# A change to a kernel

A Trainium2 kernel in raw Bass. Each change is traced through the code before it is run; then its result is given, and at the end why.

## The inputs

From the reference program:

~~~python
kernel_name = 'mk_decoder_postln_d1_seqx_r4_c090d8'
~~~

The reference program's inputs, by name, type and shape:

~~~text
x: float32 [4, 512, 512]
ctx_2048: float32 [4, 64, 512]
L0_attn_Wq: float32 [512, 512]
L0_attn_Wk: float32 [512, 512]
L0_attn_Wv: float32 [512, 512]
L0_attn_Wo: float32 [512, 512]
L0_xattn_ln_w: float32 [512]
L0_xattn_ln_b: float32 [512]
L0_xattn_wq: float32 [2048, 512]
L0_xattn_wq_scale: float32 []
L0_xattn_q_in_scale: float32 [512]
L0_xattn_wqx: float32 [2048, 512]
L0_xattn_wqx_scale: float32 []
L0_xattn_qx_in_scale: float32 [512]
L0_xattn_wk: float32 [1024, 512]
L0_xattn_wk_scale: float32 []
L0_xattn_k_in_scale: float32 [512]
L0_xattn_wv: float32 [1024, 512]
L0_xattn_wv_scale: float32 []
L0_xattn_v_in_scale: float32 [512]
L0_xattn_w_kv_x: float32 [2048, 512]
L0_xattn_qln_w: float32 [128]
L0_xattn_qln_b: float32 [128]
L0_xattn_kln_w: float32 [128]
L0_xattn_kln_b: float32 [128]
L0_xattn_qxln_w: float32 [128]
L0_xattn_qxln_b: float32 [128]
L0_xattn_kxln_w: float32 [128]
L0_xattn_kxln_b: float32 [128]
L0_xattn_wproj: float32 [512, 4096]
L0_xattn_proj_w_scale: float32 []
L0_xattn_proj_in_scale: float32 []
L0_xattn_proj_smooth: float32 [4096]
L0_ffn_w_gate_up: float32 [4096, 512]
L0_ffn_w_down: float32 [512, 2048]
~~~

## The kernel

This version passes the check below. Parts that the changes do not touch are left out, as marked.

~~~python
from contextlib import ExitStack
import concourse.bass as bass
from concourse import mybir
F32 = mybir.dt.float32
F16 = mybir.dt.float16
BF16 = mybir.dt.bfloat16
U16 = mybir.dt.uint16
ALU = mybir.AluOpType
ACT = mybir.ActivationFunctionType
AX = mybir.AxisListType
RADD = bass.bass_isa.ReduceOp.add
RMAX = bass.bass_isa.ReduceOp.max
P = 128
NB = 4
S = 512
D = 512
KT = D // P
ST = S // P
NG = 8
SC = 64
# ... lines 21 to 27 left out
Q, QX, K, V = range(4)
WCOL = {Q: (0, 256), QX: (256, 512), K: (512, 640), V: (640, 768)}
# ... lines 30 to 41 left out
    def sync(self):
        self.eng.wait_ge(self.sem, self.base + self.n)
# ... lines 44 to 49 left out
def build(nc, a, out):
    ctx = ExitStack()
    with ctx:
        def sem(name):
            return ctx.enter_context(nc.semaphore(name))
        def sb(stack, name, shape, dt=F32):
            return stack.enter_context(nc.sbuf_tensor(name, shape, dt))
        bank = [ctx.enter_context(nc.psum_tensor(f"bank{i}", [P, 512], F32)) for i in range(8)]
        S0, S1, T0, T1, OB, P0, P1, MB = bank
        SB_, TB_ = [S0, S1], [T0, T1]
        MBh = MB[:, :].bitcast(BF16)
        x1 = sb(ctx, "x1", [P, NB * ST, D])
        identf = sb(ctx, "identf", [P, P])
        identb = sb(ctx, "identb", [P, P], BF16)
        lnc = sb(ctx, "lnc", [P, 2, KT])
        insc = sb(ctx, "insc", [P, 4, KT])
        rinsc = sb(ctx, "rinsc", [P, 4, KT])
        srel = sb(ctx, "srel", [P, 4, KT])
        smax = sb(ctx, "smax", [P, 4])
        smaxp = sb(ctx, "smaxp", [P, 4])
        rsmax = sb(ctx, "rsmax", [P, 4])
        hln = sb(ctx, "hln", [P, 8])
        hlk = sb(ctx, "hlk", [P, 1])
        hlq = sb(ctx, "hlq", [P, 4])
        scal = sb(ctx, "scal", [P, 6])
        gain = sb(ctx, "gain", [P, 6])
        gain2 = sb(ctx, "gain2", [P, 6])
        vgain = sb(ctx, "vgain", [P, 1])
        pscale = sb(ctx, "pscale", [P, 1])
        cst = sb(ctx, "cst", [P, 6, 8])
        CEPS, CPOW = cst[:, 2, 0:6], cst[:, 4, 0:6]
        asum = sb(ctx, "asum", [P, NB, 2])
        asum1 = sb(ctx, "asum1", [P, NB, 2])
        asum2 = sb(ctx, "asum2", [P, 2])
# ... lines 84 to 89 stand in the diff
        rstd = sb(ctx, "rstd", [P, ST])
        yb0 = sb(ctx, "yb0", [P, D], BF16)
        yb = sb(ctx, "yb", [P, D], BF16)
        ymag = sb(ctx, "ymag", [P, D], BF16)
        yck = sb(ctx, "yck", [P, D], BF16)
        ysum = sb(ctx, "ysum", [P, D])
        stageAB = ExitStack()
        XQ = sb(stageAB, "XQ", [P, 4, KT, NB * S], BF16)
        stA = ExitStack()
        Wq, Wk, Wv, Wo = (sb(stA, f"W{c}", [P, KT, D]) for c in "qkvo")
        xT = sb(stA, "xT", [P, 2, KT, S])
        qm = sb(stA, "qm", [P, ST, D])
        kA = sb(stA, "kA", [P, ST, D])
        vT = sb(stA, "vT", [P, KT, S])
        pA = sb(stA, "pA", [P, KT, D])
        xn = sb(stA, "xn", [P, ST, D])
        xL = sb(stA, "xL", [P, KT, S])
# ... lines 107 to 112 left out
        stB = ExitStack()
        wst = sb(stB, "wst", [P, KT, NW])
        wh = sb(stB, "wh", [P, KT, NW], F16)
        wl = sb(stB, "wl", [P, KT, NW], F16)
        wpst = sb(stB, "wpst", [P, 4, D])
        wp = sb(stB, "wp", [P, 4, D], BF16)
        wkx = sb(stB, "wkx", [P, KT, 256])
        cT = sb(stB, "cT", [P, KT, NB * SC])
        rsmn = sb(stB, "rsmn", [P, D])
        rsm = sb(stB, "rsm", [P, D])
        raw = sb(stB, "raw", [P, D])
        nq = sb(stB, "nq", [P, 2, D])
        KV = sb(stB, "KV", [P, 2, ST, 256])
        kn = sb(stB, "kn", [P, ST, P])
        KVX = sb(stB, "KVX", [SC, 2, 256])
        kxn = sb(stB, "kxn", [SC, P])
        qT = sb(stB, "qT", [P, 4, S])
        kT = sb(stB, "kT", [P, S])
        kxT = sb(stB, "kxT", [P, SC])
        pr = sb(stB, "pr", [P, 2, S])
# ... lines 133 to 143 stand in the diff
        xmx = sb(stB, "xmx", [P, 2, ST])
        on = sb(stB, "on", [P, D])
        cq = sb(stB, "cq", [P, 2, D], BF16)
        cqT = sb(stB, "cqT", [P, 4, P], BF16)
        wa = sb(stB, "wa", [P, (W1 + W2)])
        stB.close()
        stageAB.close()
        stC = ExitStack()
        wch = sb(stC, "wch", [P, NCH, F])
        wgu = sb(stC, "wgu", [P, KT, 2 * F], BF16)
        wdn = sb(stC, "wdn", [P, FT, D], BF16)
        y = sb(stC, "y", [P, D])
        xi = sb(stC, "xi", [P, D])
        xib = sb(stC, "xib", [P, D], BF16)
        xiT = sb(stC, "xiT", [P, 2, KT, P], BF16)
        hs = sb(stC, "hs", [P, 2, D])
# ... lines 160 to 173 left out
        names = """small_loaded x_loaded w_loadedq w_loadedk w_loadedv w_loadedo ctx_loaded gain_stored gain_loaded
            wst_loaded wkx_loaded wpst_loaded
            consts_set ident_set insc_ready hlq_ready insc_max smax_ready gain_rows
            dve_own act_own pool_own
            qA_made kA_made sA_made vA_made mA_made yA_made xA_turned
            qA_out kA_out pA_exp vA_out mA_out xA_out
            maxA_ready pA_scaled yA_added varA_ready rstdA_ready xn_ready xq_ready
            scores_made proj_q_made proj_kv_made kvx_made av_made pt_made qt_made kt_made kxt_made
            xs_made pxt_made ct_made out_made
            max_ready exp_done raw_out kv_out kvx_out qt_out kt_out kxt_out ct_out pt_out pxt_out xexp_done
            bn_ready stats_ready nq_ready xs_sub xs_sum norm_done yck_ready cq_ready acc_done
            wh_ready wl_ready wp_ready rsm_ready
# ... lines 186 to 192 left out
        block = ctx.enter_context(nc.Block())
# ... lines 194 to 201 left out
        def _(sp):
            def load_xT(b, slot):
                sp.dma_start(xT[:, slot], a["xT"][b].rearrange("(k p) n -> p k n", p=P)).then_inc(xt_loaded[slot], 16)
            load_xT(0, 0)
            sp.dma_start(Wq[:], ktile(a["Wq"])).then_inc(s["w_loadedq"], 16)
            sp.dma_start(Wk[:], ktile(a["Wk"])).then_inc(s["w_loadedk"], 16)
            sp.dma_start(Wv[:], ktile(a["Wv"])).then_inc(s["w_loadedv"], 16)
            for dst, name in ((lnc[:], "lnc"), (insc[:], "insc"), (hln[:], "hln"), (scal[:], "scal"), (sm8[:], "smooth")):
                sp.dma_start(dst, a[name]).then_inc(s["small_loaded"], 16)
            sp.dma_start(Wo[:], ktile(a["Wo"])).then_inc(s["w_loadedo"], 16)
            for b in range(NB):
                sp.dma_start(x1[:, b * ST:(b + 1) * ST], a["x"][b].rearrange("(t p) n -> p t n", p=P)).then_inc(s["x_loaded"], 16)
            load_xT(1, 1)
            for b in range(2, NB):
                sp.wait_ge(s["vA_made"], ST * (b - 1))
                load_xT(b, b % 2)
# ... lines 218 to 231 stand in the diff
                sp.dma_start(wkx[:], a["wkvx"][g].rearrange("(k p) n -> p k n", p=P)).then_inc(s["wkx_loaded"], 16)
                if not first:
                    sp.wait_ge(s["wp_ready"], g)
                sp.dma_start(wpst[:], a["wproj"][g].rearrange("(k p) n -> p k n", p=P)).then_inc(s["wpst_loaded"], 16)
                if not first:
                    sp.wait_ge(s["rsm_ready"], g)
                sp.dma_start(rsmn[:], scratch[g].partition_broadcast(P)).then_inc(s["gain_loaded"], 16)
            abs1 = a["wgu"].rearrange("(n r) (c w) -> n (r c) w", n=TT, w=W1)
            abs2 = a["wdn"].rearrange("(n r) (c w) -> n (r c) w", n=TT, w=W2)
            def load_abs(n, first=False):
                if not first:
                    sp.wait_ge(s["abs_made"], n)
# ... lines 244 to 249 stand in the diff
                load_group(g, False, False)
                for b in range(NB):
                    load_abs(g * NB + (b - 1))
            load_abs(TT - 1)
            sp.wait_ge(s["proj_kv_made"], 4 * TT)
            for c in range(12):
                if c >= NCH:
                    sp.wait_ge(s["tern_int"], c - NCH + 1)
                dst = wch[:, c % NCH, :]
                if c < 8:
                    src = ktile(a["wgu"])[:, c // 2, (c % 2) * F:(c % 2 + 1) * F]
                else:
                    src = ktile(a["wdn"])[:, (c - 8) * 4:(c - 7) * 4, :]
                    dst = dst.rearrange("p (k n) -> p k n", k=4)
                sp.dma_start(dst, src).then_inc(chunk_loaded[c % NCH], 16)
            ov = out.rearrange("b (t p) n -> (b t) p n", p=P)
            sp.wait_ge(s["yo_ready"], 1)
            sp.dma_start(ov[0], yo[:, 0]).then_inc(out_stored[0], 16)
            sp.wait_ge(s["yo_ready"], 2)
            sp.dma_start(ov[1], yo[:, 1]).then_inc(out_stored[1], 16)
            with sp.Fori(1, NB * ST // 2) as t2:
                for par in range(2):
                    sp.wait_ge(s["yo_ready"], t2 * 2 + (par + 1))
                    sp.dma_start(ov[t2 * 2 + par], yo[:, par]).then_inc(out_stored[par], 16)
            for par in range(2):
                sp.wait_ge(out_stored[par], 16 * NB * ST // 2)
        @block.tensor
        def _(pe):
# ... lines 278 to 282 left out
            def turn_xn(b):
                for k in range(KT):
# ... lines 285 to 287 left out
                    for t in range(ST):
                        ins = nc.tensor.transpose(bank[4 + k][:, t * P:(t + 1) * P], xn[:, t, k * P:(k + 1) * P], identf[:])
                    ins.then_inc(s["xA_turned"], 1)
            def stage_a(b, slot, first):
# ... lines 292 to 306 left out
                for e in range(KT):
                    if not first:
                        pe.wait_ge(s["xA_out"], KT * b + (e + 1 - KT))
# ... lines 310 to 323 left out
            pe.wait_ge(s["ident_set"], 2)
# ... lines 325 to 327 left out
            def proj(n, j, b):
                for c in (Q, QX, K, V):
                    lo, hi = WCOL[c]
                    dst = P0[:, lo:hi] if c in (Q, QX) else P1[:, lo - 512:hi - 512]
                    if c == K:
# ... lines 333 to 339 left out
                    if c == QX:
                        ins.then_inc(s["proj_q_made"], 1)
                ins.then_inc(s["proj_kv_made"], 1)
            def kvx(n, b):
                for k in range(KT):
                    ins = mm(P1[0:SC, 0:256], cT[:, k, b * SC:(b + 1) * SC], wkx[:, k, :], start=(k == 0), stop=(k == KT - 1))
                ins.then_inc(s["kvx_made"], 1)
            def turn_q(n, j):
                pe.wait_ge(s["nq_ready"], 4 * n + j + 1)
                for h in range(4):
                    ins = nc.tensor.transpose(MB[:, h * P:(h + 1) * P], nq[:, j % 2, h * P:(h + 1) * P], identf[:])
                ins.then_inc(s["qt_made"], 1)
            def turn_k(n):
                pe.wait_ge(s["nq_ready"], 4 * n + 4)
                for t in range(ST):
                    ins = nc.tensor.transpose(MB[:, t * P:(t + 1) * P], kn[:, t, :], identf[:])
                ins.then_inc(s["kt_made"], 1)
            def turn_kx(n):
                pe.wait_ge(s["ident_set"], 2)
                pe.wait_ge(s["kt_out"], n + 1)
                nc.tensor.transpose(MB[:, 0:SC], kxn[:, :], identf[0:SC, 0:SC]).then_inc(s["kxt_made"], 1)
            def av(T, st, par, n):
                pe.wait_ge(s["pt_out"], 2 * T + 2)
                pe.wait_ge(s["norm_done"], T) if not (isinstance(T, int) and T == 0) else None
                if st == 0:
                    pe.wait_ge(s["pxt_out"], 2 * n + 2)
                for h in range(2):
                    for t in range(ST):
                        mm(OB[:, h * P:(h + 1) * P], prT[:, st % 2, h, t, :], KV[:, par, t, P:2 * P], start=(t == 0), stop=(t == ST - 1))
                for h in range(2):
                    ins = mm(OB[:, (2 + h) * P:(3 + h) * P], pxT[:, h, st, :], KVX[:, par, P:2 * P], start=True, stop=True)
                ins.then_inc(s["av_made"], 1)
            def turn_c(T, par):
                pe.wait_ge(s["cq_ready"], T + 1)
                for c in range(4):
                    ins = nc.tensor.transpose(MBh[:, c * P:(c + 1) * P], cq[:, par, c * P:(c + 1) * P], identb[:])
                ins.then_inc(s["ct_made"], 1)
            def project_out(T):
                pe.wait_ge(s["ct_out"], T + 1)
                for c in range(4):
                    ins = mm(P0[:, :], cqT[:, c, :], wp[:, c, :], start=(c == 0), stop=(c == 3))
# ... lines 381 to 392 stand in the diff
                proj(0, j, 0)
                if j:
                    if j > 1:
                        pe.wait_ge(s["qt_out"], j - 1)
                    turn_q(0, j - 1)
            pe.wait_ge(s["qt_out"], 3)
            turn_k(0)
            turn_kx(0)
            def pair(g, b, first, last):
                n = 4 * g + b
                nxt = not (last and b == 3)
                for st in range(ST):
                    T = 4 * n + st
                    lead = 4 * b + st if first else 99
                    if st == 0:
                        pe.wait_ge(s["kt_out"], n + 1)
                        pe.wait_ge(s["qt_out"], 4 * n + 3)
                    for h in range(2):
                        if lead >= 1:
                            pe.wait_ge(s["exp_done"], 2 * T + (h - 1))
                        if st == 3 and h == 0:
                            pe.wait_ge(s["qt_out"], 4 * n + 4)
                        mm(SB_[h][:], qT[:, h, st * P:(st + 1) * P], kT[:, :], start=True, stop=True).then_inc(s["scores_made"], 1)
                    def next_proj():
                        if lead >= 3:
                            pe.wait_ge(s["acc_done"], T - 2)
                        pe.wait_ge(s["raw_out"], 4 * n + 4 + st)
# ... lines 420 to 434 stand in the diff
                        if st == 0:
                            pe.wait_ge(s["kxt_out"], n + 1)
                        elif st == 1:
                            pe.wait_ge(s["xs_sub"], n + 1)
                        elif nxt:
                            pe.wait_ge(s["qt_out"], 4 * n + 4 + st - 1)
                        else:
                            pe.wait_ge(s["ct_out"], T - 2)
                        turn_c(T - 2, st % 2)
                    if nxt and st in (1, 2):
                        next_proj()
                    for h in range(2):
                        pe.wait_ge(s["exp_done"], 2 * T + h + 1)
                        if st == 1:
                            pe.wait_ge(s["pxt_out"], 2 * n + h + 1)
                        elif lead >= 1:
                            pe.wait_ge(s["pt_out"], 2 * T + (h - 1))
                        for t in range(ST):
                            ins = nc.tensor.transpose(TB_[h][:, t * P:(t + 1) * P], pr[:, h, t * P:(t + 1) * P], identf[:])
                        ins.then_inc(s["pt_made"], 1)
                        if h == 0 and (st == 0 or nxt):
                            if lead >= 2:
                                pe.wait_ge(s["ct_out"], T - 1)
                            elif st == 0:
                                pe.wait_ge(s["kxt_out"], n + 1)
                            elif st == 1:
                                pe.wait_ge(s["xs_sub"], n + 1)
                            if st == 0:
# ... lines 463 to 471 stand in the diff
                        if b == 0 and st == 2 and not first:
                            pe.wait_ge(s["wp_ready"], g + 1)
                        if lead >= 3 and (st == 0 or not nxt):
                            pe.wait_ge(s["acc_done"], T - 2)
                        pe.wait_ge(s["raw_out"], 4 * n + 4 + (st + 1 if nxt and st else 0))
                        project_out(T - 2)
                    if st == 0:
                        pe.wait_ge(s["qt_out"], 4 * n + 4)
                        pe.wait_ge(s["kxt_out"], n + 1)
                        for h in range(2):
                            for t in range(ST):
                                ins = mm(MB[:, (h * ST + t) * SC:(h * ST + t + 1) * SC], qT[:, 2 + h, t * P:(t + 1) * P], kxT[:, :], start=True, stop=True)
                        ins.then_inc(s["xs_made"], 1)
                        if nxt:
# ... lines 486 to 498 stand in the diff
                pair(0, b, True, False)
            with pe.Fori(1, NG - 1) as g:
                for b in range(NB):
                    pair(g, b, False, False)
            for b in range(NB):
                pair(NG - 1, b, False, True)
            LT = 4 * TT
            pe.wait_ge(s["ct_out"], LT - 2)
            turn_c(LT - 2, 0)
            av(LT - 1, 3, (NB - 1) % 2, TT - 1)
            pe.wait_ge(s["acc_done"], LT - 2)
            project_out(LT - 2)
            turn_c(LT - 1, 1)
            pe.wait_ge(s["acc_done"], LT - 1)
            project_out(LT - 1)
# ... lines 514 to 559 left out
            def two_tiles(t0, first, last):
                for par in range(2):
                    t = t0 + par
                    if not (last and par == 1):
                        gate_up(t + 1, 1 - par, False)
                    down(t, first and par == 0, None if last else par)
# ... lines 566 to 570 left out
        def _(act):
            act_f = nc.scalar.activation
            def copy(dst, src):
                return act_f(dst, src, ACT.Copy)
            def x_out(b):
                for k in range(KT):
                    act.wait_ge(s["xA_turned"], KT * b + k + 1)
                    if b:
                        act.wait_ge(s["xq_ready"], KT * b + (k + 1 - KT))
                    act_f(xL[:, k, :], bank[4 + k][:], ACT.Identity, bias=lnc[:, 1, k:k + 1], scale=lnc[:, 0, k:k + 1]).then_inc(s["xA_out"], 1)
            act.wait_ge(s["small_loaded"], 16 * 5)
            for b in range(NB):
                for i in range(ST):
                    act.wait_ge(s["qA_made"], ST * b + i + 1)
                    copy(qm[:, i, :], bank[i][:]).then_inc(s["qA_out"], 1)
                if b:
                    x_out(b - 1)
                for i in range(ST):
                    act.wait_ge(s["kA_made"], ST * b + i + 1)
                    copy(kA[:, i, :], bank[i][:]).then_inc(s["kA_out"], 1)
                for e in range(KT):
                    act.wait_ge(s["maxA_ready"], KT * b + e + 1)
                    act_f(pA[:, e, :], bank[4 + e][:], ACT.Exp, bias=mxA[:, e:e + 1], scale=0.25, accum_out=suA[:, e:e + 1]).then_inc(s["pA_exp"], 1)
                for f in range(KT):
                    act.wait_ge(s["vA_made"], KT * b + f + 1)
                    copy(vT[:, f, :], bank[f][:]).then_inc(s["vA_out"], 1)
                for f in range(KT):
# ... lines 598 to 611 stand in the diff
                    ins = copy(wp[:, c, :], wpst[:, c, :])
                ins.then_inc(s["wp_ready"], 1)
            def raw_kv(n, j, par):
                act.wait_ge(s["proj_q_made"], 4 * n + j + 1)
                if not (isinstance(n, int) and 4 * n + j == 0):
                    act.wait_ge(s["nq_ready"], 4 * n + j)
                copy(raw[:, :], P0[:, :]).then_inc(s["raw_out"], 1)
                act.wait_ge(s["proj_kv_made"], 4 * n + j + 1)
                copy(KV[:, par, j, :], P1[:, 0:256]).then_inc(s["kv_out"], 1)
            def kvx_out(n, par):
                act.wait_ge(s["kvx_made"], n + 1)
                copy(KVX[:, par, :], P1[0:SC, 0:256]).then_inc(s["kvx_out"], 1)
            def qt_out(n, j):
                act.wait_ge(s["qt_made"], 4 * n + j + 1)
                for c in range(2):
                    ins = act_f(qT[:, 2 * c:2 * c + 2, j * P:(j + 1) * P], MB[:, c * 256:(c + 1) * 256].rearrange("p (h s) -> p h s", h=2),
                                ACT.Identity, scale=hlq[:, 2 * c:2 * c + 1], bias=hlq[:, 2 * c + 1:2 * c + 2])
                ins.then_inc(s["qt_out"], 1)
            def kt_out(n):
                act.wait_ge(s["kt_made"], n + 1)
                act_f(kT[:, :], MB[:, :], ACT.Identity, scale=hlk[:, 0:1], bias=hln[:, 3:4]).then_inc(s["kt_out"], 1)
            def kxt_out(n):
# ... lines 634 to 642 stand in the diff
                if j:
                    qt_out(0, j - 1)
            kt_out(0)
            kxt_out(0)
            rows_proj(0)
            def sum_abs(g, b, n, first):
                act.wait_ge(s["abs_loaded"], 32 * n + 32)
                if b == 0 and not first:
                    act.wait_ge(s["abs_added"], g)
                act_f(wa[:, 0:W1], wa[:, 0:W1], ACT.Abs, accum_out=asum[:, b, 0:1])
                act_f(wa[:, W1:W1 + W2], wa[:, W1:W1 + W2], ACT.Abs, accum_out=asum[:, b, 1:2]).then_inc(s["abs_made"], 1)
            def ct_out(T):
                act.wait_ge(s["ct_made"], T + 1)
                copy(cqT[:, :, :], MBh[:, 0:512].rearrange("p (c s) -> p c s", c=4)).then_inc(s["ct_out"], 1)
            def pair(g, b, first, last):
                n = 4 * g + b
                nxt = not (last and b == 3)
                for st in range(ST):
                    T = 4 * n + st
                    lead = 4 * b + st if first else 99
                    for h in range(2):
                        act.wait_ge(s["max_ready"], 2 * T + h + 1)
                        if lead >= 1:
                            act.wait_ge(s["pt_made"], 2 * T + (h - 1))
# ... lines 667 to 676 stand in the diff
                        raw_kv(n + 1, st, (b + 1) % 2)
                    for h in range(2):
                        act.wait_ge(s["pt_made"], 2 * T + h + 1)
                        if h == 0 and lead >= 2:
                            act.wait_ge(s["av_made"], T - 1)
                        copy(prT[:, st % 2, h].rearrange("p t s -> p (t s)"), TB_[h][:]).then_inc(s["pt_out"], 1)
                        if h == 0:
                            if st == 0:
# ... lines 685 to 708 stand in the diff
                for b in range(NB):
                    pair(g, b, False, False)
            for b in range(NB):
                pair(NG - 1, b, False, True)
            LT = 4 * TT
            ct_out(LT - 2)
            ct_out(LT - 1)
            NT = NB * ST
            def xt_out(t, par):
                act.wait_ge(s["xit_made"], t + 1)
                copy(xiT[:, par, :, :], MBh[:, 0:512].rearrange("p (c s) -> p c s", c=4)).then_inc(s["xit_out"], 1)
            def xi_out(t, par):
                act.wait_ge(s["xi_added"], t + 1)
                if par or not (isinstance(t, int) and t == 0):
                    act.wait_ge(s["xit_made"], t)
                act_f(xib[:], xi[:], ACT.Copy, bias=-INT_ROUND).then_inc(s["xi_made"], 1)
# ... lines 725 to 734 left out
            def h_out(t, first):
                for u in range(2):
# ... lines 737 to 739 left out
                    copy(hT[:, 8 * u:8 * u + 8, :], bank[4 + u][:, :].bitcast(BF16).rearrange("p (c s) -> p c s", c=8)).then_inc(s["ht_out"], 1)
# ... lines 741 to 749 left out
            def two_tiles(t0, first, last):
                for par in range(2):
                    t = t0 + par
                    f = first and par == 0
                    more = not (last and par == 1)
                    for j in range(4):
                        hb_out(t, j, f)
                    for j in range(4):
                        if more:
                            silu(t + 1, 1 - par, j)
                        if j == 2 and not last:
                            xi_out(t + 2, par)
                    h_out(t, f)
                    if not last:
# ... lines 764 to 769 left out
        def _(dve):
# ... lines 771 to 798 left out
            ins.then_inc(s["insc_ready"], 1)
            for slot, c in ((0, Q), (1, Q), (2, QX), (3, QX), (4, K)):
                own.do(v.tensor_tensor(gain[:, slot:slot + 1], scal[:, c:c + 1], smax[:, c:c + 1], ALU.mult))
            own.do(v.memset(gain[:, 5:6], 1.0))
            own.do(v.tensor_tensor(vgain[:], scal[:, V:V + 1], smax[:, V:V + 1], ALU.mult))
# ... lines 804 to 812 left out
            def quant_x(b, k):
                dve.wait_ge(s["xA_out"], KT * b + k + 1)
                for c in range(4):
                    fp8_round(xL[:, k, :], rinsc[:, c, k:k + 1], XQ[:, c, k, b * S:(b + 1) * S],
                              s["xq_ready"] if c == 3 else None)
# ... lines 818 to 833 left out
            for b in range(NB):
                if b:
                    quant_x(b - 1, 0)
                    quant_x(b - 1, 1)
                for e in range(KT):
                    dve.wait_ge(s["sA_made"], KT * b + e + 1)
                    own.do(v.tensor_reduce(riA[:, e:e + 1], bank[4 + e][:], AX.X, ALU.max))
                    own.sync()
                    v.tensor_scalar(mxA[:, e:e + 1], riA[:, e:e + 1], -0.25, None, ALU.mult).then_inc(s["maxA_ready"], 1)
                for e in range(KT):
                    dve.wait_ge(s["pA_exp"], KT * b + e + 1)
                    own.do(v.reciprocal(riA[:, e:e + 1], suA[:, e:e + 1]))
                    own.sync()
                    v.tensor_scalar(pA[:, e, :], pA[:, e, :], riA[:, e:e + 1], None, ALU.mult).then_inc(s["pA_scaled"], 1)
                if b:
                    quant_x(b - 1, 2)
                    quant_x(b - 1, 3)
                for i in range(ST):
                    dve.wait_ge(s["yA_made"], ST * b + i + 1)
                    v.tensor_tensor(x1[:, b * ST + i, :], bank[i][:], x1[:, b * ST + i, :], ALU.add).then_inc(s["yA_added"], 1)
                dve.wait_ge(s["yA_added"], ST * b + ST)
# ... lines 855 to 870 stand in the diff
                    v.bn_stats(bnB[:, h, :], raw[:, h * P:(h + 1) * P])
                dve.wait_ge(s["kv_out"], 4 * n + j + 1)
                ins = v.bn_stats(bnB[:, 4, :], KV[:, par, j, 0:P])
                if j == 0:
                    dve.wait_ge(s["kvx_out"], n + 1)
                    ins = v.bn_stats(bnB[0:SC, 5, :], KVX[:, par, 0:P])
                own.do(ins)
                own.sync()
                v.memset(pad[:], 0.0)
                for h in range(6 if j == 0 else 5):
                    rows = SC if h == 5 else P
                    ins = v.bn_aggr(mvB[0:rows, h, :], bnB[0:rows, h, :])
                ins.then_inc(s["bn_ready"], 1)
            def head_norm(n, j, par):
                dve.wait_ge(s["stats_ready"], 4 * n + j + 1)
                if j == 0:
                    v.tensor_scalar(kxn[:, :], KVX[:, par, 0:P], mvB[0:SC, 5, 0:1], rdev[0:SC, 5:6], ALU.subtract, ALU.mult)
                v.tensor_scalar(kn[:, j, :], KV[:, par, j, 0:P], mvB[:, 4, 0:1], rdev[:, 4:5], ALU.subtract, ALU.mult)
                for h in range(4):
                    ins = v.tensor_scalar(nq[:, j % 2, h * P:(h + 1) * P], raw[:, h * P:(h + 1) * P], mvB[:, h, 0:1], rdev[:, h:h + 1],
                                          ALU.subtract, ALU.mult)
                ins.then_inc(s["nq_ready"], 1)
# ... lines 893 to 900 left out
                dve.wait_ge(s["norm_done"], T + 1)
                if later:
                    dve.wait_ge(s["cq_ready"], T)
                own.do(v.tensor_scalar(yb[:], on[:], FP8_MAX, -FP8_MAX, ALU.min, ALU.max))
                own.sync()
                own.do(v.tensor_scalar(ymag[:].bitcast(U16), yb[:].bitcast(U16), 0x7F80, None, ALU.bitwise_and))
                own.sync()
                v.tensor_scalar(yck[:], ymag[:], FP8_TINY, FP8_ROUND, ALU.max, ALU.mult).then_inc(s["yck_ready"], 1)
            def accumulate(T, slot):
                dve.wait_ge(s["out_made"], T + 1)
                v.scalar_tensor_tensor(out=x1[:, slot, :], in0=P0[:, :], scalar=pscale[:, 0:1], in1=x1[:, slot, :],
                                       op0=ALU.mult, op1=ALU.add).then_inc(s["acc_done"], 1)
            def take_gains(g):
                dve.wait_ge(s["gain_loaded"], 16 * g + 16)
                v.tensor_copy(rsm[:], rsmn[:]).then_inc(s["rsm_ready"], 1)
            dve.wait_ge(s["yA_made"], ST * NB)
# ... lines 917 to 928 stand in the diff
                for st in range(ST):
                    T = 4 * n + st
                    lead = 4 * b + st if first else 99
                    if lead >= 3 and st != 1:
                        accumulate(T - 3, (4 * b + st - 3) % 16)
                    for h in range(2):
                        dve.wait_ge(s["scores_made"], 2 * T + h + 1)
                        v.tensor_reduce(nmx[:, st, h:h + 1], SB_[h][:], AX.X, ALU.max, negate=True).then_inc(s["max_ready"], 1)
                    if nxt and 1 <= st:
                        head_norm(n + 1, st - 1, (b + 1) % 2)
                    if nxt and st == 3:
                        head_stats(n + 1, 3, (b + 1) % 2)
                        head_norm(n + 1, 3, (b + 1) % 2)
                    if lead >= 1:
                        attention_rows(T - 1, (st - 1) % 4, lead > 1)
                    if nxt and st in (1, 2):
                        head_stats(n + 1, st, (b + 1) % 2)
                    if b == 0 and st == 0 and not first:
                        dve.wait_ge(s["norm_done"], T)
# ... lines 948 to 953 stand in the diff
                        own.sync()
                        v.tensor_tensor(px[:].rearrange("p h t s -> p (h t) s"), MB[:, :].rearrange("p (u s) -> p u s", s=SC),
                                        xmx[:].rearrange("p h t -> p (h t)").unsqueeze(2).to_broadcast([P, 2 * ST, SC]),
# ... lines 957 to 970 stand in the diff
                own.enter(g - 1, PER_GROUP)
                for b in range(NB):
                    pair(g, b, False, False)
            own.leave(NG - 2)
            for b in range(NB):
                pair(NG - 1, b, False, True)
            LT = 4 * TT
            dve.wait_ge(s["abs_added"], NG)
            v.tensor_reduce(asum2[:], asum1[:].rearrange("p b w -> p w b"), AX.X, ALU.add).then_inc(s["abs_ready"], 1)
            accumulate(LT - 3, 13)
            attention_rows(LT - 1, 3)
            accumulate(LT - 2, 14)
            dve.wait_ge(s["absum_ready"], 1)
            own.do(v.tensor_scalar(wsc[:, 0:1], asum3[:, 0:1], 1.0 / (2 * F * D), EPS, ALU.mult, ALU.max))
            own.do(v.tensor_scalar(wsc[:, 1:2], asum3[:, 1:2], 1.0 / (F * D), EPS, ALU.mult, ALU.max))
# ... lines 986 to 1064 left out
            def two_tiles(turn, first, last):
                for par in range(2):
# ... lines 1067 to 1069 left out
                    more = not (last and par == 1)
# ... lines 1071 to 1075 left out
                    for j in range(4):
                        if more:
                            h_make(t + 1, 1 - par, j)
                        if j == 1 and not last:
# ... lines 1080 to 1083 left out
                    if not last and not (isinstance(t, int) and t + 3 >= NT):
# ... lines 1085 to 1097 left out
        def _(pool):
            g = nc.gpsimd
            own = Chain(pool, s["pool_own"])
            for m in (identf, identb):
                own.do(g.memset(m[:], 0.0))
            own.sync()
            for m in (identf, identb):
                g.affine_select(out=m[:], in_=m[:], compare_op=ALU.not_equal, fill=1.0, base=0, pattern=[[-1, P]],
                                channel_multiplier=1).then_inc(s["ident_set"], 1)
# ... lines 1107 to 1117 left out
            def deviations(tile):
                pool.wait_ge(s["bn_ready"], tile + 1)
                own.do(g.tensor_tensor(gvar[:, 0, :], mvB[:, :, 1], gain2[:], ALU.mult))
                own.sync()
                own.do(g.tensor_tensor(gvar[:, 1, :], gvar[:, 0, :], CEPS, ALU.add))
                own.sync()
                g.tensor_tensor(rdev[:], gvar[:, 1, :], CPOW, ALU.pow).then_inc(s["stats_ready"], 1)
# ... lines 1125 to 1129 left out
            def pair(gr, b, first, last):
                n = 4 * gr + b
                nxt = not (last and b == 3)
                for st in range(ST):
                    T = 4 * n + st
                    if nxt and st == 3:
# ... lines 1136 to 1138 left out
                    if nxt and st < 3:
# ... lines 1140 to 1176 left out
def layout(i):
# ... lines 1178 to 1187 left out
    return {
        "x": np.asarray(i["x"]),
        "xT": np.asarray(i["x"]).transpose(0, 2, 1),
        "ctxT": np.asarray(i["ctx_2048"]).reshape(NB * SC, D).T,
# ... lines 1192 to 1216 left out
~~~

## The check

Each version is built for the chip and then run in the instruction-level simulator with its race detector on. The run must end, and the outputs must be finite and agree with the reference within bounds. A version can fail by a data race, a semaphore race, a deadlock, NaN or inf, wrong values, a read of memory that it has not written, or a refusal by the build. The simulator fills memory that was never written with NaN and refuses most reads of bytes that still belong to an earlier tile.

## Change 1, to the kernel above

~~~diff
--- before.py
+++ after.py
@@ -84,6 +84,11 @@
         asum3 = sb(ctx, "asum3", [P, 2])
         wsc = sb(ctx, "wsc", [P, 2])
         winv = sb(ctx, "winv", [P, 2])
+        bnB = sb(ctx, "bnB", [P, 6, 6])
+        mvB = sb(ctx, "mvB", [P, 6, 2])
+        pad = sb(ctx, "pad", [P, 1])
+        gvar = sb(ctx, "gvar", [P, 2, 6])
+        rdev = sb(ctx, "rdev", [P, 6])
         mv = sb(ctx, "mv", [P, ST, 2])
         bnA = sb(ctx, "bnA", [P, ST, 6])
         vE = sb(ctx, "vE", [P, ST])
@@ -133,11 +138,6 @@
         prT = sb(stB, "prT", [P, 2, 2, ST, P])
         px = sb(stB, "px", [P, 2, ST, SC])
         pxT = sb(stB, "pxT", [SC, 2, ST, P])
-        bnB = sb(stB, "bnB", [P, 6, 6])
-        mvB = sb(stB, "mvB", [P, 6, 2])
-        pad = sb(stB, "pad", [P, 1])
-        gvar = sb(stB, "gvar", [P, 2, 6])
-        rdev = sb(stB, "rdev", [P, 6])
         nmx = sb(stB, "nmx", [P, ST, 2])
         su = sb(stB, "su", [P, ST, 4])
         ri = sb(stB, "ri", [P, 4])
@@ -218,14 +218,11 @@
             sp.wait_ge(s["gain_rows"], 1)
             sp.dma_start(scratch, rs8[:]).then_inc(s["gain_stored"], 16)
             sp.wait_ge(s["yA_made"], ST * NB)
-            sp.wait_ge(s["xA_out"], KT * NB)
-            sp.wait_ge(s["xq_ready"], KT * NB)
             sp.wait_ge(s["gain_stored"], 16)
             sp.dma_start(cT[:], ktile(a["ctxT"])).then_inc(s["ctx_loaded"], 16)
             def load_group(g, first, last):
                 if not first:
-                    sp.wait_ge(s["wl_ready"], g)
-                    sp.wait_ge(s["wh_ready"], g)
+                    sp.wait_ge(s["wl_ready"], 4 * g)
                 sp.dma_start(wst[:], a["wcat"][g].rearrange("(k p) n -> p k n", p=P)).then_inc(s["wst_loaded"], 16)
                 if not first:
                     sp.wait_ge(s["kvx_made"], NB * g)
@@ -244,6 +241,7 @@
                 sp.dma_start(wa[:, 0:W1], abs1[n]).then_inc(s["abs_loaded"], 16)
                 sp.dma_start(wa[:, W1:W1 + W2], abs2[n]).then_inc(s["abs_loaded"], 16)
             load_group(0, True, False)
+            sp.wait_ge(s["xq_ready"], KT * NB)
             for n in range(3):
                 load_abs(n, n == 0)
             with sp.Fori(1, NG) as g:
@@ -381,12 +379,11 @@
                 ins.then_inc(s["out_made"], 1)
             pe.wait_ge(s["xA_out"], KT * NB)
             pe.wait_ge(s["yA_added"], ST * NB)
-            pe.wait_ge(s["xq_ready"], KT * NB)
+            pe.wait_ge(s["xq_ready"], KT * (NB - 1))
             pe.wait_ge(s["ctx_loaded"], 16)
             pe.wait_ge(s["wkx_loaded"], 16)
             kvx(0, 0)
-            pe.wait_ge(s["wh_ready"], 1)
-            pe.wait_ge(s["wl_ready"], 1)
+            pe.wait_ge(s["wl_ready"], 4)
             for j in range(4):
                 if j:
                     pe.wait_ge(s["raw_out"], j)
@@ -420,15 +417,6 @@
                         proj(n + 1, st, (b + 1) % 4)
                     if nxt and st == 3:
                         next_proj()
-                    if st == 1:
-                        for h in range(2):
-                            pe.wait_ge(s["ident_set"], 2)
-                            if h == 0:
-                                pe.wait_ge(s["xexp_done"], n + 1)
-                            pe.wait_ge(s["pt_out"], 2 * T + (h - 1))
-                            for t in range(ST):
-                                ins = nc.tensor.transpose(TB_[h][0:SC, t * P:(t + 1) * P], px[:, h, t, :], identf[:])
-                            ins.then_inc(s["pxt_made"], 1)
                     if lead >= 1:
                         av(T - 1, (st - 1) % 4, (b if st else b - 1) % 2, n)
                     if lead >= 2:
@@ -463,9 +451,9 @@
                                 turn_q(n, 3)
                             else:
                                 turn_q(n + 1, st - 1)
-                            if st == 3:
-                                pe.wait_ge(s["qt_out"], 4 * n + 4 + 3)
-                                turn_k(n + 1)
+                        if h == 1 and st == 3 and nxt:
+                            pe.wait_ge(s["qt_out"], 4 * n + 4 + 3)
+                            turn_k(n + 1)
                     if lead >= 2:
                         if first and lead == 2:
                             pe.wait_ge(s["wp_ready"], 1)
@@ -486,13 +474,19 @@
                             pe.wait_ge(s["kv_out"], 4 * n + 4)
                             if b == 3:
                                 pe.wait_ge(s["wkx_loaded"], 16 * g + 32)
-                                pe.wait_ge(s["wh_ready"], g + 2)
-                                pe.wait_ge(s["wl_ready"], g + 2)
+                                pe.wait_ge(s["wl_ready"], 4 * g + 8)
                             kvx(n + 1, (b + 1) % 4)
                             if lead >= 2:
                                 pe.wait_ge(s["acc_done"], T - 1)
                             pe.wait_ge(s["raw_out"], 4 * n + 4)
                             proj(n + 1, 0, (b + 1) % 4)
+                        for h in range(2):
+                            pe.wait_ge(s["ident_set"], 2)
+                            pe.wait_ge(s["xexp_done"], n + 1)
+                            pe.wait_ge(s["pt_out"], 2 * T + h + 1)
+                            for t in range(ST):
+                                ins = nc.tensor.transpose(TB_[h][0:SC, t * P:(t + 1) * P], px[:, h, t, :], identf[:])
+                            ins.then_inc(s["pxt_made"], 1)
                     if st == 3 and nxt:
                         turn_kx(n + 1)
             for b in range(NB):
@@ -598,14 +592,13 @@
                     act.wait_ge(s["mA_made"], KT * b + f + 1)
                     copy(qm[:, f, :], bank[4 + f][:]).then_inc(s["mA_out"], 1)
             x_out(NB - 1)
-            def split_high(g):
+            def split_high(g, parts):
                 act.wait_ge(s["wst_loaded"], 16 * g + 16)
-                act.wait_ge(s["insc_ready"], 1)
-                for c in (Q, QX, K, V):
+                for c in parts:
                     lo, hi = WCOL[c]
                     for k in range(KT):
                         ins = act_f(wh[:, k, lo:hi], wst[:, k, lo:hi], ACT.Copy, scale=srel[:, c, k:k + 1])
-                ins.then_inc(s["wh_ready"], 1)
+                    ins.then_inc(s["wh_ready"], 1)
             def rows_proj(g):
                 act.wait_ge(s["wpst_loaded"], 16 * g + 16)
                 for c in range(4):
@@ -634,9 +627,9 @@
                 act.wait_ge(s["kxt_made"], n + 1)
                 act_f(kxT[:, :], MB[:, 0:SC], ACT.Identity, scale=hln[:, 6:7], bias=hln[:, 7:8]).then_inc(s["kxt_out"], 1)
             act.wait_ge(s["yA_made"], ST * NB)
-            act.wait_ge(s["xq_ready"], KT * NB)
             act.wait_ge(s["hlq_ready"], 1)
-            split_high(0)
+            act.wait_ge(s["insc_ready"], 1)
+            split_high(0, (K, V, Q, QX))
             kvx_out(0, 0)
             for j in range(4):
                 raw_kv(0, j, 0)
@@ -667,10 +660,8 @@
                         act_f(pr[:, h, :], SB_[h][:], ACT.Exp, bias=nmx[:, st, h:h + 1], accum_out=su[:, st, h:h + 1]).then_inc(s["exp_done"], 1)
                     if nxt and st == 3:
                         raw_kv(n + 1, st, (b + 1) % 2)
-                    if st == 1:
-                        for h in range(2):
-                            act.wait_ge(s["pxt_made"], 2 * n + h + 1)
-                            copy(pxT[:, h].rearrange("p t s -> p (t s)"), TB_[h][0:SC, :]).then_inc(s["pxt_out"], 1)
+                        if b == 2 and not last:
+                            split_high(g + 1, (K, V))
                     if lead >= 2:
                         ct_out(T - 2)
                     if nxt and st in (1, 2):
@@ -685,24 +676,26 @@
                                 qt_out(n, 3)
                             elif nxt:
                                 qt_out(n + 1, st - 1)
-                            if st == 3 and nxt:
-                                kt_out(n + 1)
+                        if h == 1 and st == 3 and nxt:
+                            kt_out(n + 1)
                     if st == 2:
                         sum_abs(g, b, n, first)
                     if b == 0 and st == 1 and not first:
                         act.wait_ge(s["out_made"], T - 1)
                         rows_proj(g)
+                    if st == 0 and b == 3 and not last:
+                        split_high(g + 1, (Q, QX))
                     if st == 0:
                         act.wait_ge(s["xs_sub"], n + 1)
                         act_f(px[:, :, :, :], px[:, :, :, :], ACT.Exp).then_inc(s["xexp_done"], 1)
                         if nxt:
                             kvx_out(n + 1, (b + 1) % 2)
                             raw_kv(n + 1, 0, (b + 1) % 2)
+                        for h in range(2):
+                            act.wait_ge(s["pxt_made"], 2 * n + h + 1)
+                            copy(pxT[:, h].rearrange("p t s -> p (t s)"), TB_[h][0:SC, :]).then_inc(s["pxt_out"], 1)
                     if st == 3 and nxt:
                         kxt_out(n + 1)
-                    if st == 3 and b == 2 and not last:
-                        act.wait_ge(s["proj_kv_made"], 4 * n + 8)
-                        split_high(g + 1)
             for b in range(NB):
                 pair(0, b, True, False)
             with act.Fori(1, NG - 1) as g:
@@ -855,16 +848,14 @@
                 ln_rows(lambda t: x1[:, b * ST + t, :], lambda t: x1[:, b * ST + t, :], None, False, 2 * b + 1)
                 own.sync()
                 ln_rows(lambda t: x1[:, b * ST + t, :], lambda t: xn[:, t, :], s["xn_ready"], True, 2 * b + 2)
-            for k in range(KT):
-                quant_x(NB - 1, k)
-            def split_low(g):
-                dve.wait_ge(s["wh_ready"], g + 1)
-                for c in (Q, QX, K, V):
+            def split_low(g, parts):
+                for c in parts:
                     lo, hi = WCOL[c]
+                    dve.wait_ge(s["wh_ready"], 4 * g + {K: 1, V: 2, Q: 3, QX: 4}[c])
                     for k in range(KT):
                         ins = v.scalar_tensor_tensor(out=wl[:, k, lo:hi], in0=wst[:, k, lo:hi], scalar=srel[:, c, k:k + 1],
                                                      in1=wh[:, k, lo:hi], op0=ALU.mult, op1=ALU.subtract)
-                ins.then_inc(s["wl_ready"], 1)
+                    ins.then_inc(s["wl_ready"], 1)
             def head_stats(n, j, par):
                 dve.wait_ge(s["raw_out"], 4 * n + j + 1)
                 for h in range(4):
@@ -917,12 +908,14 @@
             dve.wait_ge(s["wh_ready"], 1)
             own.do(v.memset(mvB[:], 0.0))
             own.sync()
-            split_low(0)
+            split_low(0, (K, V, Q, QX))
+            for j in range(4):
+                quant_x(NB - 1, j)
+                head_stats(0, j, 0)
+                head_norm(0, j, 0)
+            own.sync()
             take_gains(0)
             dve.wait_ge(s["rsm_ready"], 1)
-            for j in range(4):
-                head_stats(0, j, 0)
-                head_norm(0, j, 0)
             def pair(g, b, first, last):
                 n = 4 * g + b
                 nxt = not (last and b == 3)
@@ -948,6 +941,8 @@
                         take_gains(g)
                         dve.wait_ge(s["rsm_ready"], g + 1)
                     if st == 0:
+                        if b == 3 and not last:
+                            split_low(g + 1, (Q,))
                         dve.wait_ge(s["xs_made"], n + 1)
                         xs = MB[:, :].rearrange("p (h t s) -> p h t s", h=2, t=ST)
                         own.do(v.tensor_reduce(xmx[:, :, :], xs, AX.X, ALU.max))
@@ -957,14 +952,15 @@
                                         ALU.subtract).then_inc(s["xs_sub"], 1)
                         if lead >= 2:
                             accumulate(T - 2, (4 * b - 2) % 16)
+                        if b == 3 and not last:
+                            split_low(g + 1, (QX,))
                         if nxt:
                             head_stats(n + 1, 0, (b + 1) % 2)
                         dve.wait_ge(s["xexp_done"], n + 1)
                         v.tensor_reduce(su[:, :, 2:4].rearrange("p t h -> p h t"), px[:, :, :, :], AX.X, ALU.add).then_inc(s["xs_sum"], 1)
                         dve.wait_ge(s["xs_sum"], n + 1)
                     if st == 3 and b == 2 and not last:
-                        dve.wait_ge(s["proj_kv_made"], 4 * n + 8)
-                        split_low(g + 1)
+                        split_low(g + 1, (K, V))
             for b in range(NB):
                 pair(0, b, True, False)
             with dve.Fori(1, NG - 1) as g:
~~~

### Trace

1. The diff in order.
 - bnB, mvB, pad, gvar and rdev move from `stB` to `ctx`.
 - SP drops `xA_out`/`xq_ready` before the cT load. The wst reload waits only `wl_ready, 4 * g`. An `xq_ready` 16 wait now stands before load_abs.
 - PE's prologue waits xq_ready 12 and wl_ready 4.
 - The px transposes (TB_ banks, pxt_made) move from st 1 to the end of st 0.
 - turn_k (MB) moves behind h == 1, and kvx waits `4 * g + 8`.
 - ACT's split_high takes parts, with K,V at b 2 st 3 and Q,QX at b 3 st 0. pxT copies move to st 0 and kt_out behind h == 1.
 - DVE's split_low takes parts and waits per part. quant_x(3, j) is interleaved with head_stats/head_norm. take_gains comes later.

2. Which stage B bytes lie over xL, which quant_x(3) still reads? Offsets after XQ in stA: four W at 0..32768, xT ..49152, qm ..57344, kA ..65536, vT ..73728, pA ..81920, xn ..90112, xL 90112..98304.
 In stB, with NW 768: wst ..12288, wh ..18432, wl ..24576, wpst ..32768, wp ..36864, wkx ..40960, cT ..45056, rsmn ..47104, rsm ..49152, raw ..51200, nq ..55296, KV ..63488, kn ..65536, KVX ..67584, kxn ..68096, qT ..76288, kT ..78336, kxT ..78592, pr ..82688, prT ..90880, px ..92928, pxT ..97024, then nmx, su, ri, xmx (to 97184), on ..99232, cq ..101280, cqT ..102304, wa.
 Only prT and later tiles touch xL. The five small tiles used to stand right behind pxT, inside xL, and now stand in ctx.

3. Who writes those high tiles before quant_x(3, 3) ends? nmx and px are written by DVE inside pair, after the quantising loop. su and prT are written by ACT after `max_ready`, which DVE raises in pair. pxT comes later still. on, cq and cqT follow attention. wa is loaded behind `sp.wait_ge(s["xq_ready"], KT * NB)`. xL is safe.

4. Low tiles: load_group(0) and cT cover bytes 0..47104, i.e. W and xT. SP has waited `yA_made` 16, and PE matmuls complete in program order, so its reads of W, xT, qm, vT and pA are over. pr overlaps xn's first 768 bytes. PE read xn before xA_turned, and ACT turned that into xA_out before it could reach pr. raw and KV over qm/kA are written by ACT after its yA_made wait. Any stA scratch of fp8_round is in left-out lines.

5. Space. The stage B sum is the same with the tiles in either stack: in bare tile sizes ctx 40532, XQ 65536, stB 105360 (wa taken as 768 floats, since 2M and 1M elements over 32 x 128 give W1 512 and W2 256), plus 268, makes 211696 against about 208 KiB. That matches the old total. In bare tile sizes stage A gains 268: 40800 + 65536 + 98304 = 204640 plus small left-out tiles. Stage C cannot be totalled, but its growth in bare tile sizes is 268 bytes.

6. PE prologue with xq_ready 12: proj(0, j, 0) reads XQ columns of b 0, counts 1..4. Batch 3's columns are first read by proj(3, 0, 3), in pair(0, 2). By then PE has waited nq_ready 4, via turn_k(0), and the nq_ready of head_norm(0, 3) comes after quant_x(3, 3) on the FIFO DVE. PSUM: xA_out 16 clears banks 4..7 and yA_added 16 clears banks 0..3. Closed.

7. Prologue cycle? ACT x_out(3) needs xq_ready 9..12, from quant_x(2). ACT then splits four parts: wh_ready 1..4. DVE waits 1,2,3,4 in the order K,V,Q,QX, matching the tuple, and raises wl_ready to 4. PE proceeds, ACT raw_kv follows, and quant_x waits only for xA_out. The loop gives head_stats(0, 0), nq_ready 1, then raw_kv(0, 1). No cycle. take_gains waits an unblocked load, and its first reader is in attention.

8. Group counts. For g = 0, b = 2, n = 2: ACT raw_kv(3, 3) waits proj_kv_made 4*3+4 = 16 = 4n+8, so every proj of group 0 is done before split_high(1, K,V) overwrites wh. DVE's dropped proj wait is covered by wh_ready 5 and 6. At b = 3, Q and QX give wh_ready 7 and 8, wl_ready 8, and PE waits 4*0+8. Middle g = 3: wl_ready 16 + 4 = 20, wait 4*3+8 = 20. Last: `not last` stops the splits, g = 6 having reached 32; nxt is false at b 3.

9. wst reload: `wl_ready, 4 * g` needs DVE's QX part of group g-1, which itself waited for wh_ready 4g. ACT's read of wst is therefore finished too. Can the load be late for b 2? SP, after load_abs(2) (needs abs_made 2, pair 1), loads wst for g 1 at once, since wl_ready is 4. Its next blocks, kvx_made 4 and wp_ready 1, come at pair 2 st 0 or before. sum_abs(2) already has its data. No stall.

10. Could DVE's split_low(Q) at b 3 st 0 hang before xs_made? It waits for ACT, which passes ct_out(T-2), both pt copies and qt_out(n, 3), then `split_high(g + 1, (Q, QX))` before its xs_sub wait. PE's path there needs exp_done (maxima already made), nq_ready 4n+4 (made at the earlier st 3), av with norm_done T-1. None needs DVE's later work. accumulate(T-2) then QX, then PE's kvx: acyclic.

11. px transposes at st 0: PE waits xexp_done n+1 and `pt_out` 2T+h+1, so prT's copy has left TB_[h]. ACT copies after pxt_made 2n+h+1. At st 1 PE waits pxt_out 2n+h+1 before rewriting TB_[h]. pxT's old contents are read by av(T-1, 3), issued earlier on PE in the same st 0, before pxt_made. av(·, 0) at st 1 waits pxt_out 2n+2. px is rewritten by DVE only after the next xs_made, behind these transposes in PE order. The loops sit outside `if nxt` on both engines, so pair 31 gets them.

12. Hang by the new placement? ACT order: exp px, kvx_out, raw_kv(n+1, 0), pxT copies. PE order: kvx, proj, transposes. Same order. DVE's head_stats(n+1, 0) waits things ACT makes before the copies.

13. turn_k after h 1: it waits qt_out 4n+7, raised by ACT after the h 0 copy; ACT copies h 1, then kt_out. MB holds turn_q(n+1, 2) until that qt_out. turn_kx waits kt_out n+2. kT's last reads, scores of st 3, precede kt_made. nq_ready for k comes from DVE's st 3 head_norm, needing raw_out 4n+8, given before ACT's K,V split. Clean.

14. The own chain: head_stats keeps one own.do and split_low has none, so the printed hunks leave PER_GROUP unchanged. The added own.sync waits for a count already issued.

15. No fault found. The riskiest access is ACT and SP writing stage B tiles while quant_x still reads xL. It closes by the byte layout plus the moved xq_ready wait before load_abs. Left-out scratch and stage C space are the remaining doubt. The forecast is a pass.

Verdict before the run: it passes the check (chance of passing: 86 in 100).

### Result

The version passed the check.

## Why change 1 passed

A near version read memory that it had not written, or went out of bounds:

~~~text
RuntimeError: Attempt to read data for sbuf tensor xL (id: 51) accessed memory that's potentially conflicting with
  - bnB (line 56, 
~~~

From that version to this one:

~~~diff
--- before.py
+++ after.py
@@ -85,4 +85,9 @@
         wsc = sb(ctx, "wsc", [P, 2])
         winv = sb(ctx, "winv", [P, 2])
+        bnB = sb(ctx, "bnB", [P, 6, 6])
+        mvB = sb(ctx, "mvB", [P, 6, 2])
+        pad = sb(ctx, "pad", [P, 1])
+        gvar = sb(ctx, "gvar", [P, 2, 6])
+        rdev = sb(ctx, "rdev", [P, 6])
         mv = sb(ctx, "mv", [P, ST, 2])
         bnA = sb(ctx, "bnA", [P, ST, 6])
@@ -134,9 +139,4 @@
         px = sb(stB, "px", [P, 2, ST, SC])
         pxT = sb(stB, "pxT", [SC, 2, ST, P])
-        bnB = sb(stB, "bnB", [P, 6, 6])
-        mvB = sb(stB, "mvB", [P, 6, 2])
-        pad = sb(stB, "pad", [P, 1])
-        gvar = sb(stB, "gvar", [P, 2, 6])
-        rdev = sb(stB, "rdev", [P, 6])
         nmx = sb(stB, "nmx", [P, ST, 2])
         su = sb(stB, "su", [P, ST, 4])
~~~

The riskiest part is running each `quant_x(NB - 1, j)` in one loop with `head_stats(0, j, 0)` and `head_norm(0, j, 0)`, so that the later `quant_x` calls follow the earlier `head_stats` calls, because stage B tiles are now in use while stage A's `xL` is still being read. Counted from the end of `XQ`, with NW taken as 768, `xL` spans bytes 90112 to 98304 and `pxT` ends at 97024.

In the near version bnB, mvB, pad, gvar and rdev followed `pxT`, at 97024 to 97368, wholly inside `xL` and inside its k = 3 slice (96256 to 98304). DVE ran `v.memset(mvB[:], 0.0)` and `v.bn_stats(bnB[:, h, :], ...)` before later `quant_x` reads. The message names that pair: a read of `xL` conflicting with `bnB`. The reading instruction is likely one of those in `quant_x`.

`bnB = sb(ctx, "bnB", [P, 6, 6])` and its four neighbours give these tiles bytes of their own. The stage B tiles still over `xL` (`prT`, `px`, `pxT`, `nmx`, `su`, `ri`, `xmx`, `on`) are first written only once DVE is in `pair`, after the last `quant_x`.

The kernel before the change had the same overlap but ran all four `quant_x(NB - 1, k)` before the memset. The deciding rule, that reused bytes must not be written before the old tile's last read, comes from the check and the message.

On a chip. No chip run of this version is shown, and a pass in the simulator leaves that open.

The trace in hindsight. The forecast was right. Steps 2 and 3 decided it: offsets 90112 to 98304 for `xL`, 97024 for the end of `pxT`, and the 268 bytes of the moved tiles all recount correctly.

Step 15 is false in part: "closes by the byte layout plus the moved xq_ready wait". `wa` starts at 102304, past the end of `xL`, so that wait does not protect `xL`; it can matter only for stage A tiles in left-out lines.

Step 2 takes NW as 768 and step 5 takes `wa` as 768 floats, both from left-out lines. Step 4 leaves the scratch of `fp8_round` open, and step 5 leaves stage C space open. The pass settles both for the simulator and build.

To carry over. When work on an old stage's tile is interleaved with the next stage's first work, lay both stages' tiles out in bytes and check every new-stage tile written before the old tile's last read, small statistics tiles included.
